# A change to a kernel

A Trainium2 kernel in raw Bass. Each change is traced through the code before it is run; then its result is given, and at the end why.

## The inputs

From the reference program:

~~~python
kernel_name = 'mk_flamingo_gated_d2_seqx_r8_3d45a7'
~~~

The reference program's inputs, by name, type and shape:

~~~text
x: float32 [8, 128, 512]
ctx_4096: float32 [8, 128, 512]
mask_1x1xSxS2_ff0: float32 [1, 1, 128, 128]
g_xattn: float32 [2]
g_ffn: float32 [2]
L0_ffn_W_base: float32 [512, 512]
L0_ffn_b_base: float32 [512]
L0_ffn_W_gate: float32 [8, 512]
L0_ffn_A: float32 [8, 16, 512]
L0_ffn_B: float32 [8, 512, 16]
L1_xattn_Wq: float32 [4096, 512]
L1_xattn_Wk: float32 [1024, 512]
L1_xattn_Wv: float32 [1024, 512]
L1_xattn_Wo: float32 [512, 4096]
L1_xattn_q_norm_w: float32 [128]
L1_xattn_k_norm_w: float32 [128]
L1_ffn_lora_A: float32 [8, 16, 512]
L1_ffn_lora_B: float32 [8, 512, 16]
L1_ffn_W: float32 [512, 512]
L1_ffn_bias: float32 [512]
L1_ffn_lora_weights: float32 [8]
~~~

## The kernel

This version passes the check below. Parts that the changes do not touch are left out, as marked.

~~~python
from contextlib import ExitStack
import concourse.bass as bass
from concourse import mybir
F32 = mybir.dt.float32
F32R = mybir.dt.float32r
ALU = mybir.AluOpType
ACT = mybir.ActivationFunctionType
AX = mybir.AxisListType
P = 128
B = 8
D = 512
CH = D // P
# ... lines 13 to 21 left out
(K_FWD, K_FWD_SW, V_ODD, V_ODD_SW, W_ODD, C_INV1, C_INV2,
 E_INV1, E_INV2, O_INV1, O_INV2, IDENT) = range(12)
N_DFT = 12
def need(eng, sem, value, hold=False):
    if isinstance(value, int) and value <= 0:
        return
    eng.wait_ge(sem, value)
    if hold and not isinstance(value, int):
        eng.nop(nofuse=True)
def cols(start, n):
    return slice(start, start + n) if isinstance(start, int) else bass.ds(start, n)
def flamingo_kernel(nc, x, ctx_n, ctx_t, mask, gates, dft_d, wbase_d, wag_d, bb_d, bcat_d,
                    wq_d, wkv_d, wo_d, qn_d, kn_d, lA_d, lB_d, lw_d, w1_d, b1_d, out):
    with ExitStack() as top:
        def sem(name):
            return top.enter_context(nc.semaphore(name))
        def sb(stack, name, shape, dt=F32):
            return stack.enter_context(nc.sbuf_tensor(name, shape, dt))
        bank = [top.enter_context(nc.psum_tensor(f"bank{i}", [P, 512], F32)) for i in range(8)]
        xres = sb(top, "xres", [P, B * D])
        nT_hi = sb(top, "nT_hi", [P, CH, B * P], F32R)
        nT_lo = sb(top, "nT_lo", [P, CH, B * P], F32R)
        cT_hi = sb(top, "cT_hi", [P, CH, B * P], F32R)
# ... lines 45 to 66 left out
        def first_high(act):
            act.wait_ge(ld_wq[0], 16)
            act.activation(wq_hi[0][:], wq_raw[:, 0, :], ACT.Copy).then_inc(wq_h, 1)
            act.wait_ge(ld_wkv, 16)
            act.activation(wkv_hi[:], wkv_raw[:], ACT.Copy).then_inc(wkv_h, 1)
        def first_low(pool):
            pool.wait_ge(wq_h, 1)
            pool.tensor_tensor(wq_lo[0][:], wq_raw[:, 0, :], wq_hi[0][:].bitcast(F32), ALU.subtract).then_inc(wq_l, 1)
            pool.wait_ge(wkv_h, 1)
            pool.tensor_tensor(wkv_lo[:], wkv_raw[:], wkv_hi[:].bitcast(F32), ALU.subtract).then_inc(wkv_l, 1)
# ... lines 77 to 85 left out
        phase_a(nc, sem, sb, bank, xres, nT_hi, nT_lo, cT_hi, cT_lo, gate, ident, neghalf,
                x, ctx_n, ctx_t, gates, dft_d, wbase_d, wag_d, bb_d, bcat_d, first_weights, first_high, first_low)
        phase_c(nc, sem, sb, bank, xres, nT_hi, nT_lo, cT_hi, cT_lo, gate, ident, neghalf,
# ... lines 89 to 91 left out
def phase_a(nc, sem, sb, bank, xres, nT_hi, nT_lo, cT_hi, cT_lo, gate, ident, neghalf,
            x, ctx_n, ctx_t, gates, dft_d, wbase_d, wag_d, bb_d, bcat_d, first_weights, first_high, first_low):
    with ExitStack() as st:
# ... lines 95 to 97 left out
        ctxt = sb(st, "ctxt", [P, CH, P])
        dft = sb(st, "dft", [P, N_DFT, P])
# ... lines 100 to 103 left out
        wbase = sb(st, "wbase", [P, CH, D])
        wag = sb(st, "wag", [P, CH, ER + E])
        bcat = sb(st, "bcat", [P, D])
        bb = sb(st, "bb", [P, D])
        gates_in = sb(st, "gates_in", [P, 4])
        f_stat = sb(st, "f_stat", [P, 6])
        f_mv = sb(st, "f_mv", [P, 2])
        f_rstd = sb(st, "f_rstd", [P, 1])
        nx = sb(st, "nx", [P, D])
        kf = sb(st, "kf", [P, 4, D])
# ... lines 114 to 131 left out
        h_mv = sb(st, "h_mv", [P, 2])
        h_rstd = sb(st, "h_rstd", [P, 1])
        n1 = sb(st, "n1", [P, D])
        n1T = sb(st, "n1T", [P, CH, P])
# ... lines 136 to 146 left out
        hwT = sb(st, "hwT", [P, P])
        g_stat = sb(st, "g_stat", [P, 6])
        g_mv = sb(st, "g_mv", [P, 2])
        g_rstd = sb(st, "g_rstd", [P, 1])
        n2 = sb(st, "n2", [P, D])
        ld_g = sem("a_gates_loaded")
        CUTS = (0, 1, 3, B)
        ld_x = [sem(f"a_x_loaded{i}") for i in range(3)]
        ld_c = sem("a_ctx_loaded")
        ld_ct = sem("a_ctx_turned_loaded")
# ... lines 157 to 162 left out
        f_stats = sem("a_f_stats")
        f_root = sem("a_f_root")
        f_norm = sem("a_f_norm")
# ... lines 166 to 170 left out
        op_l = sem("a_out_products_low")
        q_fwd = sem("a_q_transformed")
        k_fwd = sem("a_ctx_transformed")
        k_copied = sem("a_ctx_dfts_copied")
# ... lines 175 to 181 left out
        w_copied = sem("a_lag_weights_copied")
        w_fwd = sem("a_lag_weights_transformed")
        o_prod = sem("a_out_products")
        f_out = sem("a_f_out")
        f_added = sem("a_f_added")
        h_stats = sem("a_h_stats")
        h_root = sem("a_h_root")
        h_norm = sem("a_h_norm")
        h_trans = sem("a_h_turned")
        h_copied = sem("a_h_copied")
        h_low = sem("a_router_ready")
        h_step = sem("a_router_steps")
        routed = sem("a_route_weights")
        h_exp = sem("a_router_exp")
        hw_trans = sem("a_hw_turned")
        hw_copied = sem("a_hw_copied")
        h_out = sem("a_h_out")
        h_bias = sem("a_bias_added")
        h_added = sem("a_h_added")
        g_stats = sem("a_g_stats")
        g_root = sem("a_g_root")
        g_norm = sem("a_g_norm")
        g_trans = sem("a_g_turned")
        g_hi = sem("a_g_high")
        g_lo = sem("a_g_low")
        ct_hi = sem("a_ctx_turned_high")
        ct_lo = sem("a_ctx_turned_low")
        PICK = 5
        ROUTE = 7
        def xb(b):
# ... lines 212 to 225 stand in the diff
            def _(sp):
                def load_batches(i):
                    a, z = CUTS[i], CUTS[i + 1]
                    sp.dma_start(xres[:, a * D:z * D].rearrange("p (b d) -> p b d", d=D),
                                 x[a:z].rearrange("b p d -> p b d")).then_inc(ld_x[i], 16)
                def row(d, i):
                    return d[i] if isinstance(i, int) else d[bass.ds(i, 1)].rearrange("a p n -> p (a n)")
                def load_ctx(b):
                    need(sp, cx_l, b)
                    sp.dma_start(ctxn[:], row(ctx_n, b)).then_inc(ld_c, 16)
                def load_turned_ctx(b):
                    need(sp, ct_lo, b)
                    sp.dma_start(ctxt[:].rearrange("p c t -> p (c t)"), row(ctx_t, b)).then_inc(ld_ct, 16)
                load_batches(0)
                load_ctx(0)
                sp.dma_start(dft[:], dft_d[:]).then_inc(ld_dft, 16)
                sp.dma_start(gates_in[:], gates[:]).then_inc(ld_g, 16)
                load_batches(1)
                load_ctx(1)
                sp.dma_start(wag[:], wag_d[:]).then_inc(ld_w[1], 16)
                sp.dma_start(wbase[:], wbase_d[:]).then_inc(ld_w[0], 16)
                sp.dma_start(bb[:], bb_d[:]).then_inc(ld_w[3], 16)
                sp.dma_start(bcat[:], bcat_d[:]).then_inc(ld_w[2], 16)
                load_turned_ctx(0)
                load_batches(2)
                load_ctx(2)
                load_turned_ctx(1)
                first_weights(sp)
                with sp.Fori(3, B) as b:
                    load_ctx(b)
                    load_turned_ctx(b - 1)
                load_turned_ctx(B - 1)
            @block.gpsimd
            def _(pool):
                pool.memset(neghalf[:], -0.5).then_inc(consts, 1)
                pool.memset(ninth[:], NEG).then_inc(consts, 1)
                pool.memset(lg[:], NEG).then_inc(consts, 1)
                pool.memset(two[:], NEG).then_inc(consts, 1)
                pool.wait_ge(consts, 4)
                def inverse_root(stats, root, mv, rstd, n):
                    need(pool, stats, 2 * n + 2, hold=True)
                    pool.tensor_scalar(mv[:, 1:2], mv[:, 1:2], LN_EPS, None, ALU.add).then_inc(root, 1)
                    need(pool, root, 2 * n + 1)
                    pool.tensor_tensor(rstd[:], mv[:, 1:2], neghalf[:, 0:1], ALU.pow).then_inc(root, 1)
                def slot(b):
                    if on(b):
                        need(pool, picked, PICK * b + PICK)
                        need(pool, w_trans, b)
                        pool.tensor_tensor(wlagn[:], wlag[:],
                                           wrec[:].unsqueeze(2).broadcast_to([P, CH, P]),
# ... lines 276 to 299 stand in the diff
                    need(pool, cx_h, b + 1)
                    pool.tensor_tensor(cx_lo[:], ctxn[:], cx_hi[:].bitcast(F32), ALU.subtract).then_inc(cx_l, 1)
                def low_products(b, which):
                    for i in which:
                        need(pool, op_h, 4 * b + i + 1)
                        pool.tensor_tensor(op_lo[:, i, :], op[:, i, :], op_hi[:, i, :].bitcast(F32),
                                           ALU.subtract).then_inc(op_l, 1)
                low_ctx(0)
                inverse_root(f_stats, f_root, f_mv, f_rstd, 0)
                inverse_root(f_stats, f_root, f_mv, f_rstd, 1)
                low_ctx(1)
                pool.wait_ge(bias_gated, 1)
                looped(pool, slot)
            @block.scalar
            def _(act):
                def high_ctx(b):
                    need(act, ld_c, 16 * b + 16)
                    need(act, k_fwd, 4 * b)
                    act.activation(cx_hi[:], ctxn[:], ACT.Copy).then_inc(cx_h, 1)
                def high_products(b, which):
                    need(act, f_out, b)
                    for i in which:
                        need(act, o_prod, 4 * b + i + 1)
                        act.activation(op_hi[:, i, :], op[:, i, :], ACT.Copy).then_inc(op_h, 1)
                def copy_ctx_dfts(b, which):
                    for i in which:
                        if i % 2 == 0:
                            need(act, o_prod, 4 * b + i - 2)
# ... lines 328 to 333 stand in the diff
                            act.activation(elag[:, j, :], bank[0][:, j * P:(j + 1) * P], ACT.Exp,
                                           bias=ntop[:, j:j + 1]).then_inc(e_lag, 1)
                    if on(b - 2):
# ... lines 337 to 369 stand in the diff
                act.wait_ge(ld_dft, 16)
                act.activation(fwd_hi[:], dft[:, K_FWD:K_FWD + 4, :], ACT.Copy).then_inc(dft_h, 1)
                act.activation(inv_hi[:], dft[:, E_INV1:E_INV1 + 4, :], ACT.Copy).then_inc(dft_h, 1)
                act.wait_ge(ld_g, 16)
                act.activation(gate[:], gates_in[:], ACT.Tanh).then_inc(tanhed, 1)
                copy_ctx_dfts(0, range(4))
                high_ctx(1)
                looped(act, slot)
            @block.tensor
            def _(pe):
                pe.wait_ge(ld_dft, 16)
                def three_pass(out, l_hi, l_lo, r_hi, r_lo, start, stop):
                    pe.matmul(out, l_hi, r_hi, start=start, stop=False)
                    pe.matmul(out, l_hi, r_lo, start=False, stop=False)
                    return pe.matmul(out, l_lo, r_hi, start=False, stop=stop)
                def q_transform(b):
                    need(pe, f_norm, b + 1)
                    need(pe, e_lag, CH * b)
                    pe.matmul(bank[0][:], dft[:, K_FWD, :], nx[:], start=True, stop=True).then_inc(q_fwd, 1)
                def ctx_transform(b, i):
                    if i == 0:
                        need(pe, cx_l, b + 1)
                        need(pe, g_lo, b - 3)
# ... lines 393 to 400 stand in the diff
                        for j in range(CH):
                            o = bank[0][:, j * P:(j + 1) * P]
                            pe.matmul(o, prod1[:, j * P:(j + 1) * P], dft[:, C_INV1, :], start=True, stop=False)
# ... lines 404 to 409 stand in the diff
                        for i in range(4):
                            need(pe, op_l, 4 * b - 3 + i)
                            t = three_pass(bank[3][:], inv_hi[:, i, :], inv_lo[:, i, :], op_hi[:, i, :],
                                           op_lo[:, i, :], i == 0, i == 3)
                        t.then_inc(f_out, 1)
                    if on(b - 2):
                        need(pe, h_step, ROUTE * (b - 1))
# ... lines 417 to 440 stand in the diff
                        pe.matmul(bank[3][:], dft[:, K_FWD, :], wT[:], start=True, stop=True).then_inc(w_fwd, 1)
# ... lines 442 to 451 stand in the diff
                        need(pe, h_copied, b)
                        for c in range(CH):
                            t = pe.matmul(bank[7][:, 0:ER + E], n1T[:, c, :], wag[:, c, :],
                                          start=(c == 0), stop=(c == CH - 1))
                        t.then_inc(h_low, 1)
# ... lines 457 to 473 stand in the diff
                    ctx_transform(0, i)
                looped(pe, slot)
            @block.vector
            def _(dve):
                def statistics(b, stat, mv, done):
                    dve.bn_stats(stat[:], xb(b)).then_inc(done, 1)
                    need(dve, done, 2 * b + 1, hold=True)
                    dve.bn_aggr(mv[:], stat[:]).then_inc(done, 1)
                def normalise(dst, b, mv, rstd, root, done):
                    need(dve, root, 2 * b + 2)
                    dve.tensor_scalar(dst[:], xb(b), mv[:, 0:1], rstd[:], ALU.subtract, ALU.mult).then_inc(done, 1)
                def corr_products(b):
                    need(dve, k_copied, 4 * b + 1)
                    need(dve, q_fwd, b + 1)
                    dve.tensor_tensor(prod1[:], bank[0][:], kf[:, 0, :], ALU.mult).then_inc(c_prod, 1)
                    need(dve, k_copied, 4 * b + 2)
                    dve.tensor_tensor(prod2[:], bank[0][:], kf[:, 1, :], ALU.mult).then_inc(c_prod, 1)
                def pick_lags(b):
                    need(dve, corr, b + 1, hold=True)
                    for j in range(CH):
                        t = dve.max(top8[:, j, :], bank[0][:, j * P:(j + 1) * P])
                    t.then_inc(picked, 1)
                    need(dve, picked, PICK * b + 1)
                    dve.tensor_scalar(ntop[:], top8[:, :, 0], -1.0, None, ALU.mult).then_inc(picked, 1)
                    for j in range(CH):
                        t = dve.match_replace(rest8[:, j, :], top8[:, j, :], bank[0][:, j * P:(j + 1) * P], NEG)
                    t.then_inc(picked, 1)
                    need(dve, picked, PICK * b + 3, hold=True)
                    for j in range(CH):
                        t = dve.max(next8[:, j, :], rest8[:, j, :])
# ... lines 504 to 513 left out
                    for j in range(CH):
                        t = dve.scalar_tensor_tensor(wlag[:, j, :], rest9[:, j, :], NEG, elag[:, j, :],
                                                     ALU.is_equal, ALU.mult, accum_out=wsum[:, j:j + 1])
                    t.then_inc(picked, 1)
                    need(dve, picked, PICK * b + 4)
                    dve.reciprocal(wrec[:], wsum[:]).then_inc(picked, 1)
                def route(b):
                    n = ROUTE * b
                    need(dve, h_low, b + 1)
                    dve.tensor_copy(lg[:, 0:E], bank[7][:, ER:ER + E]).then_inc(h_step, 1)
                    need(dve, h_step, n + 1, hold=True)
                    dve.max(lg8[:], lg[:, 0:E]).then_inc(h_step, 1)
                    need(dve, h_step, n + 2)
                    dve.tensor_scalar(nlg[:], lg8[:, 0:1], -1.0, None, ALU.mult).then_inc(h_step, 1)
                    dve.tensor_copy(two[:, 0:2], lg8[:, 0:2]).then_inc(h_step, 1)
                    need(dve, h_step, n + 4, hold=True)
                    dve.match_replace(lgr[:], two[:], lg[:], NEG).then_inc(h_step, 1)
                    need(dve, h_step, n + 5)
                    need(dve, h_exp, b + 1)
                    dve.scalar_tensor_tensor(rw[:], lgr[:, 0:E], NEG, eg[:], ALU.is_equal, ALU.mult,
                                             accum_out=rsum[:]).then_inc(h_step, 1)
                    need(dve, h_step, n + 6)
                    dve.reciprocal(rrec[:], rsum[:]).then_inc(routed, 1)
                    need(dve, routed, 2 * b + 1)
                    dve.tensor_scalar(rwn[:], rw[:], rrec[:], None, ALU.mult).then_inc(routed, 1)
                    need(dve, routed, 2 * b + 2)
                    dve.tensor_tensor(hw[:].rearrange("p (e r) -> p e r", e=E),
                                      bank[7][:, 0:ER].rearrange("p (e r) -> p e r", e=E),
                                      rwn[:].unsqueeze(2).broadcast_to([P, E, R]), ALU.mult).then_inc(h_step, 1)
                def slot(b):
                    if on(b):
                        pick_lags(b)
                    if on(b - 1):
                        need(dve, f_out, b)
                        dve.scalar_tensor_tensor(xb(b - 1), bank[3][:], gate[:, 0:1], xb(b - 1),
# ... lines 549 to 592 stand in the diff
                dve.wait_ge(ld_dft, 16)
                for i, (lo, hi, m) in enumerate(((fwd_lo, fwd_hi, K_FWD), (inv_lo, inv_hi, E_INV1))):
                    dve.wait_ge(dft_h, i + 1)
                    dve.tensor_tensor(lo[:], dft[:, m:m + 4, :], hi[:].bitcast(F32), ALU.subtract).then_inc(dft_l, 1)
                dve.tensor_copy(ident[:], dft[:, IDENT, :]).then_inc(ident_done, 1)
                corr_products(0)
                dve.wait_ge(ld_x[1], 16)
                statistics(1, f_stat, f_mv, f_stats)
                normalise(nx, 1, f_mv, f_rstd, f_root, f_norm)
                dve.wait_ge(tanhed, 1)
                dve.wait_ge(ld_w[3], 16)
                dve.tensor_scalar(bb[:], bb[:], gate[:, 1:2], None, ALU.mult).then_inc(bias_gated, 1)
                looped(dve, slot)
def phase_c(nc, sem, sb, bank, xres, nT_hi, nT_lo, cT_hi, cT_lo, gate, ident, neghalf,
            wq_raw, wo_raw, wkv_raw, maskt, norm_w, ld_wq, ld_wo, ld_wkv, ld_mask, ld_norm,
            wkv_hi, wkv_lo, wq_hi, wq_lo, wkv_h, wkv_l, wq_h, wq_l,
            wq_d, wkv_d, wo_d, lA_d, lB_d, lw_d, w1_d, b1_d, out):
    LAG = 4
    N = G * B
    WQ_SLOT = {2: (0,), 3: (1,), 4: (2,), 5: (3,)}
    WO_SLOT = {1: (0, 1, 2, 3)}
    LOW_SLOT = {0: (0,), 2: (1,), 3: (2, 3)}
    with ExitStack() as st:
        qT_hi = sb(st, "qT_hi", [P, HG, B * P], F32R)
        qT_lo = sb(st, "qT_lo", [P, HG, B * P], F32R)
        kT = sb(st, "kT", [P, B, 2, P], F32R)
        v_hi = sb(st, "v_hi", [P, B * P], F32R)
        v_lo = sb(st, "v_lo", [P, B * P], F32R)
        wq_hi = wq_hi + [sb(st, f"wq_hi{h}", [P, CH * P], F32R) for h in range(1, HG)]
        wq_lo = wq_lo + [sb(st, f"wq_lo{h}", [P, CH * P], F32R) for h in range(1, HG)]
# ... lines 623 to 649 left out
        we_hi, we_lo = cT_hi[:, :, 0:D], cT_lo[:, :, 0:D]
        tT_hi, tT_lo = nT_hi, nT_lo
# ... lines 652 to 714 left out
        def batch(g, s, first):
            b = B * g + s - first if isinstance(g, int) else -1
            return b if 0 <= b < B else None
        def chunk(g, s):
            c = B * g + s - FOLD if isinstance(g, int) else -1
            return c if 0 <= c < CH else None
        def xb(b):
            return xres[:, b * D:(b + 1) * D]
# ... lines 723 to 734 left out
        def on(g, s, ahead):
            return not isinstance(g, int) or 0 <= B * g + s + ahead < N
        def soon(g, s):
            return s == 2 or (isinstance(g, int) and g == 0 and s == 1)
# ... lines 739 to 741 left out
        with nc.Block() as block:
            @block.sync
            def _(sp):
                def row(d, i):
                    return d[i] if isinstance(i, int) else d[bass.ds(i, 1)].rearrange("a p n -> p (a n)")
# ... lines 747 to 774 left out
            def _(pool):
                pool.memset(ones[:], 1.0).then_inc(ones_set, 1)
                def low_wq(g, h):
                    need(pool, wq_h, HG * g + h + 1)
                    pool.tensor_tensor(wq_lo[h][:], wq_raw[:, h, :], wq_hi[h][:].bitcast(F32),
                                       ALU.subtract).then_inc(wq_l, 1)
                def low_wkv(g):
                    need(pool, wkv_h, g + 1)
                    pool.tensor_tensor(wkv_lo[:], wkv_raw[:], wkv_hi[:].bitcast(F32),
                                       ALU.subtract).then_inc(wkv_l, 1)
                def low_wo(g, h):
                    need(pool, wo_h, HG * g + h + 1)
                    pool.tensor_tensor(wo_lo[:, h, :], wo_raw[:, h, :], wo_hi[:, h, :].bitcast(F32),
                                       ALU.subtract).then_inc(wo_l, 1)
                for h in range(1, HG):
                    low_wq(0, h)
                def slot(g, s):
                    n = B * g + s
                    filling = isinstance(g, int) and g < 0
# ... lines 794 to 797 left out
                    if b is not None:
                        pool.wait_ge(coefd, 3)
                        pool.wait_ge(d_norm, b + 1)
                        pool.tensor_tensor(xb(b), xb(b), bg, ALU.add).then_inc(d_bias, 1)
                    if on(g, s, 0):
                        need(pool, recip, n + 1)
                        need(pool, pt_done, n)
                        pool.tensor_tensor(probn[:], prob[:], erec[:].unsqueeze(2).broadcast_to([P, HG, P]),
                                           ALU.mult).then_inc(normed, 1)
                    if on(g, s, LAG):
                        need(pool, k_sq, n + LAG + 1, hold=True)
                        pool.tensor_scalar(kse[:], kss[:], P * RMS_EPS, None, ALU.add).then_inc(k_eps, 1)
# ... lines 810 to 821 left out
                    if b is not None:
                        i = b % 2
                        pool.wait_ge(d_stats, 2 * b + 2)
                        pool.tensor_scalar(d_mv[:, i, 1:2], d_mv[:, i, 1:2], LN_EPS, None,
                                           ALU.add).then_inc(d_root, 1)
# ... lines 827 to 832 left out
                    for c in LOW_SLOT.get(s, ()) if chunk(g, 0) == 0 else ():
                        pool.wait_ge(we_h, c + 1)
                        pool.tensor_tensor(we_lo[:, c, :], w1[:, c, :], we_hi[:, c, :].bitcast(F32),
                                           ALU.subtract).then_inc(we_l, 1)
                loops(pool, slot)
            @block.scalar
            def _(act):
                def high_wq(g, h):
                    need(act, ld_wq[h], 16 * g + 16)
                    need(act, q_done, B * (g - 1) + HG + h + 1)
                    act.activation(wq_hi[h][:], wq_raw[:, h, :], ACT.Copy).then_inc(wq_h, 1)
                def high_wkv(g):
                    need(act, ld_wkv, 16 * g + 16)
                    need(act, kv_done, B * g)
                    act.activation(wkv_hi[:], wkv_raw[:], ACT.Copy).then_inc(wkv_h, 1)
                def high_wo(g, h):
                    need(act, ld_wo[h], 16 * g + 16)
                    need(act, y_done, B * g)
                    act.activation(wo_hi[:, h, :], wo_raw[:, h, :], ACT.Copy).then_inc(wo_h, 1)
# ... lines 852 to 858 left out
                def high_probs(n):
                    need(act, pt_done, n)
                    act.activation(pT_hi[:], pt_bank[:], ACT.Copy).then_inc(p_h, 1)
                for h in range(1, HG):
                    high_wq(0, h)
                def slot(g, s):
                    n = B * g + s
                    filling = isinstance(g, int) and g < 0
# ... lines 867 to 872 left out
                    if b is not None:
                        act.wait_ge(turned, b + 1)
                        act.activation(tT_hi[:, :, b * P:(b + 1) * P], t_bank[:].rearrange("p (c t) -> p c t", c=CH),
                                       ACT.Copy).then_inc(t_h, 1)
                    if on(g, s, LAG):
                        first = 0 if s >= 4 else 4
                        need(act, q_done, n + LAG + 1)
                        act.activation(qT_hi[:, s % HG, first * P:(first + 4) * P], q_bank[:],
                                       ACT.Copy).then_inc(q_h, 1)
                    if on(g, s, LAG - 1):
                        need(act, kt_done, n + LAG)
                        act.activation(kT[:, (s + LAG - 1) % B, 0, :], kt_bank, ACT.Copy,
# ... lines 885 to 894 left out
                    if on(g, s, LAG):
# ... lines 896 to 898 left out
                        act.activation(v_hi[:, at(s, LAG)], kv_bank[:, P:2 * P], ACT.Copy).then_inc(v_h, 1)
                    if on(g, s, -1):
                        need(act, o_done, n)
                        need(act, y_done, n - 1)
                        act.activation(oT_hi[:], o_bank[:], ACT.Copy).then_inc(o_h, 1)
# ... lines 904 to 910 left out
                    if c is not None:
                        act.wait_ge(we_sum, c + 1)
                        act.wait_ge(kv_done, N - LAG)
                        act.activation(we_hi[:, c, :], w1[:, c, :], ACT.Copy).then_inc(we_h, 1)
# ... lines 915 to 917 left out
            def _(pe):
# ... lines 919 to 938 left out
                def project_q(g, s):
# ... lines 940 to 947 left out
                    for c in range(CH):
                        w = slice(c * P, (c + 1) * P)
                        t = three_pass(q_bank[:], wq_hi[h][:, w], wq_lo[h][:, w],
                                       nT_hi[:, c, half], nT_lo[:, c, half], c == 0, c == CH - 1)
# ... lines 952 to 960 left out
                def project_kv(g, s):
# ... lines 962 to 967 left out
                    for c in range(CH):
                        w = slice(c * 2 * P, (c + 1) * 2 * P)
                        t = three_pass(kv_bank[:, 0:2 * P], cT_hi[:, c, at(s, LAG)], cT_lo[:, c, at(s, LAG)],
# ... lines 971 to 1072 left out
            def _(dve):
# ... lines 1074 to 1076 left out
                dve.tensor_scalar(wqk[:], norm_w[:, 0:1], float(P) ** 0.5, None, ALU.mult).then_inc(wqk_done, 1)
                dve.wait_ge(wqk_done, 1)
                dve.tensor_scalar(wqk[:], wqk[:], norm_w[:, 1:2], None, ALU.mult).then_inc(wqk_done, 1)
                dve.wait_ge(wqk_done, 2)
                def slot(g, s):
                    n = B * g + s
                    if chunk(g, s) == 0:
                        dve.wait_ge(ld_d[1], 16)
                        dve.wait_ge(ld_d[2], 16)
                        dve.tensor_scalar(coef[:], lw[:], 2.0, None, ALU.mult).then_inc(coefd, 1)
                        dve.wait_ge(coefd, 1)
                        dve.tensor_scalar(lBc, lBc, coef[:], None, ALU.mult).then_inc(coefd, 1)
                    if on(g, s, 0):
# ... lines 1090 to 1093 left out
                        for part, more in ((1, maskt), (0, None)):
                            for h in range(HG):
                                o = s_banks[h // 2][:, (h % 2 * 2 + part) * P:(h % 2 * 2 + part + 1) * P]
                                t = dve.scalar_tensor_tensor(score[:, h, :], o, rq[:, h, s:s + 1],
                                                             score[:, h, :] if more is None else more[:],
                                                             ALU.mult, ALU.add)
# ... lines 1100 to 1105 left out
                    if b is not None:
# ... lines 1107 to 1112 left out
                        dve.tensor_scalar(n3[i], xb(b), d_mv[:, i, 0:1], d_rstd[:, i:i + 1],
                                          ALU.subtract, ALU.mult).then_inc(d_norm, 1)
                    b = batch(g, s, TURN)
                    if b is not None:
                        dve.wait_ge(t_h, b + 1)
                        dve.tensor_tensor(tT_lo[:, :, b * P:(b + 1) * P],
                                          t_bank[:].rearrange("p (c t) -> p c t", c=CH),
                                          tT_hi[:, :, b * P:(b + 1) * P].bitcast(F32),
                                          ALU.subtract).then_inc(t_l, 1)
                    b = batch(g, s, PROD)
                    if b is not None:
# ... lines 1124 to 1127 left out
                        dve.scalar_tensor_tensor(y[b % 2], f_banks[b % 2][:], gate[:, 3:4], xb(b),
                                                 ALU.mult, ALU.add).then_inc(ysum, 1)
                    if on(g, s, LAG - 1):
                        need(dve, k_h, n + LAG)
                        dve.scalar_tensor_tensor(kT[:, (s + LAG - 1) % B, 1, :], kt_bank, wqk[:],
                                                 kT[:, (s + LAG - 1) % B, 0, :].bitcast(F32),
                                                 ALU.mult, ALU.subtract).then_inc(k_l, 1)
                    if on(g, s, -1) and soon(g, s):
                        low_probs(n)
                    if on(g, s, LAG):
# ... lines 1138 to 1141 left out
                        dve.tensor_tensor(qT_lo[:, s % HG, half], q_bank[:],
                                          qT_hi[:, s % HG, half].bitcast(F32), ALU.subtract).then_inc(q_l, 1)
# ... lines 1144 to 1150 left out
                    if c is not None:
                        dve.wait_ge(ld_d[3], 16)
                        dve.wait_ge(folded, c + 1)
                        dve.tensor_tensor(w1[:, c, :], y_bank[:], w1[:, c, :], ALU.add).then_inc(we_sum, 1)
                        if c == CH - 1:
                            dve.wait_ge(ld_d[4], 16)
                            dve.tensor_scalar(bg, bg, gate[:, 3:4], None, ALU.mult).then_inc(coefd, 1)
                    if on(g, s, LAG):
# ... lines 1159 to 1161 left out
                        dve.tensor_scalar(knat[:], kv_bank[:, 0:P], rk[:], None, ALU.mult).then_inc(k_nat, 1)
                        dve.tensor_tensor(v_lo[:, at(s, LAG)], kv_bank[:, P:2 * P],
                                          v_hi[:, at(s, LAG)].bitcast(F32), ALU.subtract).then_inc(v_l, 1)
                    if on(g, s, LAG):
                        need(dve, ss_done, n + LAG + 1)
                        need(dve, rq_done, n + LAG)
                        dve.tensor_scalar(qss[:], ss_bank, P * RMS_EPS, None, ALU.add).then_inc(ss_out, 1)
                    if on(g, s, -1):
                        need(dve, o_h, n)
                        dve.tensor_tensor(oT_lo[:], o_bank[:], oT_hi[:].bitcast(F32),
                                          ALU.subtract).then_inc(o_l, 1)
                    if on(g, s, -2) and s == 2:
                        add_out(g, s)
                def low_probs(n):
                    need(dve, p_h, n)
                    dve.tensor_tensor(pT_lo[:], pt_bank[:], pT_hi[:].bitcast(F32), ALU.subtract).then_inc(p_l, 1)
# ... lines 1178 to 1181 left out
                def add_out(g, s):
# ... lines 1183 to 1186 left out
                    dve.scalar_tensor_tensor(xb(b), y_bank[:], gate[:, 2:3], xb(b),
                                             ALU.mult, ALU.add).then_inc(y_add, 1)
                    if batch(g, s, STAT) is not None:
# ... lines 1190 to 1193 left out
                        dve.bn_stats(d_stat[:, i, :], xb(b)).then_inc(d_stats, 1)
# ... lines 1195 to 1225 left out
def kernel(**inputs):
# ... lines 1227 to 1234 left out
    laid = {
# ... lines 1236 to 1240 left out
        "dft": dft_constants(),
        "wbase": chunked(a["L0_ffn_W_base"]),
        "wag": np.concatenate([chunked(a["L0_ffn_A"].reshape(ER, D)), chunked(a["L0_ffn_W_gate"])], axis=2),
        "bb": np.broadcast_to(a["L0_ffn_b_base"], (P, D)),
        "bcat": a["L0_ffn_B"].transpose(0, 2, 1).reshape(ER, D),
# ... lines 1246 to 1265 left out
    flamingo_kernel(nc, by["x"], by["ctx_n"], by["ctx_t"], by["mask"], by["gates"], by["dft"], by["wbase"],
                    by["wag"], by["bb"], by["bcat"], by["wq"], by["wkv"], by["wo"], by["qn"], by["kn"],
# ... lines 1268 to 1270 left out
~~~

## The check

Each version is built for the chip and then run in the instruction-level simulator with its race detector on. The run must end, and the outputs must be finite and agree with the reference within bounds. A version can fail by a data race, a semaphore race, a deadlock, NaN or inf, wrong values, a read of memory that it has not written, or a refusal by the build. The simulator fills memory that was never written with NaN and refuses most reads of bytes that still belong to an earlier tile.

## Change 1, to the kernel above

~~~diff
--- before.py
+++ after.py
@@ -212,14 +212,12 @@
             return xres[:, cols(b * D, D)]
         def on(b):
             return not isinstance(b, int) or 0 <= b < B
-        def ending(b):
-            return isinstance(b, int) and b >= B
         def looped(eng, slot):
             for b in range(3):
                 slot(b)
             with eng.Fori(3, B - 2) as b:
                 slot(b)
-            for b in range(B - 2, B + 2):
+            for b in range(B - 2, B + 3):
                 slot(b)
         with nc.Block() as block:
             @block.sync
@@ -276,24 +274,23 @@
                                            ALU.mult).then_inc(w_norm, 1)
                     if on(b - 1):
                         inverse_root(h_stats, h_root, h_mv, h_rstd, b - 1)
-                    if on(b - 2):
-                        inverse_root(g_stats, g_root, g_mv, g_rstd, b - 2)
-                    if on(b):
-                        low_products(b, (0, 1))
                     if on(b + 2):
                         inverse_root(f_stats, f_root, f_mv, f_rstd, b + 2)
-                    if on(b):
-                        low_products(b, (2, 3))
-                    if on(b + 2):
-                        low_ctx(b + 2)
+                    if on(b - 1):
+                        need(pool, h_norm, b)
+                        pool.tensor_tensor(xb(b - 1), xb(b - 1), bb[:], ALU.add).then_inc(h_bias, 1)
                     if on(b):
                         here = cols(b * P, P)
                         need(pool, ct_hi, b + 1)
                         pool.tensor_tensor(cT_lo[:, :, here], ctxt[:], cT_hi[:, :, here].bitcast(F32),
                                            ALU.subtract).then_inc(ct_lo, 1)
-                    if on(b - 1):
-                        need(pool, h_norm, b)
-                        pool.tensor_tensor(xb(b - 1), xb(b - 1), bb[:], ALU.add).then_inc(h_bias, 1)
+                        low_products(b, (0, 1, 2))
+                    if on(b - 2):
+                        inverse_root(g_stats, g_root, g_mv, g_rstd, b - 2)
+                    if on(b):
+                        low_products(b, (3,))
+                    if on(b + 2):
+                        low_ctx(b + 2)
                     if isinstance(b, int) and b == B - 1:
                         first_low(pool)
                 def low_ctx(b):
@@ -328,6 +325,11 @@
                         need(act, k_fwd, 4 * b + i + 1)
                         act.activation(kf[:, i, :], bank[1 + i % 2][:], ACT.Copy).then_inc(k_copied, 1)
                 def slot(b):
+                    if on(b - 3):
+                        need(act, g_trans, b - 2)
+                        act.activation(nT_hi[:, :, cols((b - 3) * P, P)],
+                                       bank[1][:].rearrange("p (c t) -> p c t", c=CH),
+                                       ACT.Copy).then_inc(g_hi, 1)
                     if on(b):
                         need(act, picked, PICK * b + 3)
                         for j in range(CH):
@@ -337,33 +339,27 @@
                         need(act, hw_trans, b - 1)
                         act.activation(hwT[:], bank[5][:, 0:P], ACT.Copy).then_inc(hw_copied, 1)
                     if on(b):
+                        need(act, ld_ct, 16 * b + 16)
+                        act.activation(cT_hi[:, :, cols(b * P, P)], ctxt[:], ACT.Copy).then_inc(ct_hi, 1)
                         need(act, w_trans, b + 1)
                         act.activation(wT[:], bank[4][:], ACT.Copy).then_inc(w_copied, 1)
                     if on(b - 1):
                         need(act, h_trans, b)
                         act.activation(n1T[:].rearrange("p c t -> p (c t)"), bank[5][:],
                                        ACT.Copy).then_inc(h_copied, 1)
+                    if on(b):
+                        high_products(b, (0, 1))
                     if on(b + 1):
                         copy_ctx_dfts(b + 1, (0, 1))
                     if on(b):
-                        high_products(b, (0, 1))
+                        high_products(b, (2, 3))
                     if on(b + 1):
                         copy_ctx_dfts(b + 1, (2, 3))
-                    if on(b):
-                        high_products(b, (2, 3))
+                    if on(b + 2):
+                        high_ctx(b + 2)
                     if on(b - 1):
                         need(act, h_step, ROUTE * (b - 1) + 3)
                         act.activation(eg[:], lg[:, 0:E], ACT.Exp, bias=nlg[:]).then_inc(h_exp, 1)
-                    if on(b - 2):
-                        need(act, g_trans, b - 1)
-                        act.activation(nT_hi[:, :, cols((b - 2) * P, P)],
-                                       bank[1][:].rearrange("p (c t) -> p c t", c=CH),
-                                       ACT.Copy).then_inc(g_hi, 1)
-                    if on(b + 2):
-                        high_ctx(b + 2)
-                    if on(b):
-                        need(act, ld_ct, 16 * b + 16)
-                        act.activation(cT_hi[:, :, cols(b * P, P)], ctxt[:], ACT.Copy).then_inc(ct_hi, 1)
                     if isinstance(b, int) and b == B - 1:
                         first_high(act)
                 high_ctx(0)
@@ -393,8 +389,10 @@
                     need(pe, k_copied, 4 * b + i - 1)
                     three_pass(bank[1 + i % 2][:], fwd_hi[:, i, :], fwd_lo[:, i, :], cx_hi[:], cx_lo[:],
                                True, True).then_inc(k_fwd, 1)
-                def base_product(c, start=False, stop=False):
-                    return pe.matmul(bank[6][:], n1T[:, c, :], wbase[:, c, :], start=start, stop=stop)
+                def base_products(b):
+                    need(pe, h_added, b)
+                    for c in range(CH):
+                        pe.matmul(bank[6][:], n1T[:, c, :], wbase[:, c, :], start=(c == 0), stop=False)
                 def slot(b):
                     if on(b):
                         need(pe, c_prod, 2 * b + 2)
@@ -404,6 +402,13 @@
                             t = pe.matmul(o, prod2[:, j * P:(j + 1) * P], dft[:, C_INV2, :],
                                           start=False, stop=True)
                         t.then_inc(corr, 1)
+                    if on(b - 3):
+                        need(pe, g_norm, b - 2)
+                        need(pe, k_copied, 4 * b + 3 if not isinstance(b, int) else min(4 * b + 3, 4 * B))
+                        for c in range(CH):
+                            t = pe.transpose(bank[1][:, c * P:(c + 1) * P], n2[:, c * P:(c + 1) * P],
+                                             dft[:, IDENT, :])
+                        t.then_inc(g_trans, 1)
                     if on(b - 1):
                         if isinstance(b, int) and b == 1:
                             pe.wait_ge(dft_l, 2)
@@ -417,24 +422,17 @@
                         pe.transpose(bank[5][:, 0:P], hw[:], dft[:, IDENT, :]).then_inc(hw_trans, 1)
                     if on(b + 1):
                         q_transform(b + 1)
-                    if on(b - 2):
-                        if ending(b):
-                            base_product(CH - 1)
-                        need(pe, hw_copied, b - 1)
-                        t = pe.matmul(bank[6][:], hwT[:], bcat[:], start=False, stop=ending(b))
-                        if ending(b):
-                            t.then_inc(h_out, 1)
-                    if on(b + 1):
-                        ctx_transform(b + 1, 0)
-                        ctx_transform(b + 1, 1)
+                    if on(b - 2) and not (isinstance(b, int) and b == B + 1):
+                        base_products(b - 2)
                     if on(b):
                         need(pe, w_norm, b + 1)
                         need(pe, o_prod, 4 * b)
                         for j in range(CH):
                             t = pe.transpose(bank[4][:, j * P:(j + 1) * P], wlagn[:, j, :], dft[:, IDENT, :])
                         t.then_inc(w_trans, 1)
-                    if on(b - 2) and not ending(b):
-                        base_product(CH - 1, stop=True).then_inc(h_out, 1)
+                    if on(b + 1):
+                        ctx_transform(b + 1, 0)
+                        ctx_transform(b + 1, 1)
                     if on(b):
                         need(pe, w_copied, b + 1)
                         need(pe, f_added, b)
@@ -442,10 +440,15 @@
                         pe.matmul(bank[4][:], dft[:, W_ODD, :], wT[:], start=True, stop=True).then_inc(w_fwd, 1)
                     if on(b - 1):
                         need(pe, h_norm, b)
+                        need(pe, hw_copied, b - 1)
                         for c in range(CH):
                             t = pe.transpose(bank[5][:, c * P:(c + 1) * P], n1[:, c * P:(c + 1) * P],
                                              dft[:, IDENT, :])
                         t.then_inc(h_trans, 1)
+                    if on(b - 2):
+                        need(pe, hw_copied, b - 1)
+                        pe.matmul(bank[6][:], hwT[:], bcat[:], start=False, stop=True).then_inc(h_out, 1)
+                    if on(b - 1):
                         if isinstance(b, int) and b == 1:
                             for w in ld_w[0:3]:
                                 pe.wait_ge(w, 16)
@@ -457,17 +460,8 @@
                     if on(b + 1):
                         ctx_transform(b + 1, 2)
                         ctx_transform(b + 1, 3)
-                    if on(b - 2):
-                        need(pe, g_norm, b - 1)
-                        need(pe, k_copied, 4 * b + 7 if not isinstance(b, int) else min(4 * b + 7, 4 * B))
-                        for c in range(CH):
-                            t = pe.transpose(bank[1][:, c * P:(c + 1) * P], n2[:, c * P:(c + 1) * P],
-                                             dft[:, IDENT, :])
-                        t.then_inc(g_trans, 1)
-                    if on(b - 1):
-                        need(pe, h_added, b - 1)
-                        for c in range(CH - 1):
-                            base_product(c, start=(c == 0))
+                    if isinstance(b, int) and b == B:
+                        base_products(B - 1)
                 q_transform(0)
                 pe.wait_ge(dft_l, 1)
                 for i in range(4):
@@ -549,44 +543,42 @@
                                                  ALU.mult, ALU.add).then_inc(f_added, 1)
                         need(dve, f_added, b, hold=True)
                         statistics(b - 1, h_stat, h_mv, h_stats)
+                    if on(b - 3):
+                        need(dve, g_hi, b - 2)
+                        dve.tensor_tensor(nT_lo[:, :, cols((b - 3) * P, P)],
+                                          bank[1][:].rearrange("p (c t) -> p c t", c=CH),
+                                          nT_hi[:, :, cols((b - 3) * P, P)].bitcast(F32),
+                                          ALU.subtract).then_inc(g_lo, 1)
+                    if on(b + 2):
+                        if isinstance(b, int) and b + 2 == CUTS[2]:
+                            dve.wait_ge(ld_x[2], 16)
+                        statistics(b + 2, f_stat, f_mv, f_stats)
+                    if on(b - 1):
+                        normalise(n1, b - 1, h_mv, h_rstd, h_root, h_norm)
+                    if on(b + 2):
+                        need(dve, q_fwd, b + 2)
+                        normalise(nx, b + 2, f_mv, f_rstd, f_root, f_norm)
+                    if on(b):
+                        need(dve, op_l, 4 * b)
+                        need(dve, w_fwd, 2 * b + 1)
+                        dve.tensor_tensor(op[:, 0, :], bank[3][:], kf[:, 0, :], ALU.mult).then_inc(o_prod, 1)
+                        dve.tensor_tensor(op[:, 1, :], bank[3][:], kf[:, 1, :], ALU.mult).then_inc(o_prod, 1)
+                        need(dve, w_fwd, 2 * b + 2)
+                        dve.tensor_tensor(op[:, 2, :], bank[4][:], kf[:, 2, :], ALU.mult).then_inc(o_prod, 1)
+                        dve.tensor_tensor(op[:, 3, :], bank[4][:], kf[:, 3, :], ALU.mult).then_inc(o_prod, 1)
+                    if on(b + 1):
+                        corr_products(b + 1)
                     if on(b - 2):
                         need(dve, h_out, b - 1)
                         need(dve, h_bias, b - 1)
                         dve.scalar_tensor_tensor(xb(b - 2), bank[6][:], gate[:, 1:2], xb(b - 2),
                                                  ALU.mult, ALU.add).then_inc(h_added, 1)
-                    if on(b - 1):
-                        normalise(n1, b - 1, h_mv, h_rstd, h_root, h_norm)
-                    if on(b):
-                        need(dve, op_l, 4 * b)
-                        need(dve, w_fwd, 2 * b + 1)
-                        dve.tensor_tensor(op[:, 0, :], bank[3][:], kf[:, 0, :], ALU.mult).then_inc(o_prod, 1)
-                        dve.tensor_tensor(op[:, 1, :], bank[3][:], kf[:, 1, :], ALU.mult).then_inc(o_prod, 1)
-                    if on(b - 2):
                         need(dve, h_added, b - 1, hold=True)
                         statistics(b - 2, g_stat, g_mv, g_stats)
-                    if on(b):
-                        need(dve, w_fwd, 2 * b + 2)
-                        dve.tensor_tensor(op[:, 2, :], bank[4][:], kf[:, 2, :], ALU.mult).then_inc(o_prod, 1)
-                        dve.tensor_tensor(op[:, 3, :], bank[4][:], kf[:, 3, :], ALU.mult).then_inc(o_prod, 1)
+                    if on(b - 1):
+                        route(b - 1)
                     if on(b - 2):
                         normalise(n2, b - 2, g_mv, g_rstd, g_root, g_norm)
-                    if on(b + 1):
-                        corr_products(b + 1)
-                    if on(b + 2):
-                        if isinstance(b, int) and b + 2 == CUTS[2]:
-                            dve.wait_ge(ld_x[2], 16)
-                        statistics(b + 2, f_stat, f_mv, f_stats)
-                    if on(b - 1):
-                        route(b - 1)
-                    if on(b + 2):
-                        need(dve, q_fwd, b + 2)
-                        normalise(nx, b + 2, f_mv, f_rstd, f_root, f_norm)
-                    if on(b - 2):
-                        need(dve, g_hi, b - 1)
-                        dve.tensor_tensor(nT_lo[:, :, cols((b - 2) * P, P)],
-                                          bank[1][:].rearrange("p (c t) -> p c t", c=CH),
-                                          nT_hi[:, :, cols((b - 2) * P, P)].bitcast(F32),
-                                          ALU.subtract).then_inc(g_lo, 1)
                 dve.wait_ge(ld_x[0], 16)
                 statistics(0, f_stat, f_mv, f_stats)
                 normalise(nx, 0, f_mv, f_rstd, f_root, f_norm)
~~~

### Trace

1. Diff in order.
- `looped` tail runs b=B-2..B+2 (6..10); `ending` is removed.
- Pool: order is now h root, f root, bias add, `cT_lo`, low products 0–2, g root, low product 3, `low_ctx(b + 2)`.
- ACT: `nT_hi` moves to the slot head, for b-3. `cT_hi` goes before `wT`, products 0,1 before DFT copies 0,1, and `high_ctx` before the router Exp.
- PE: `base_products` does all four into bank 6. The g transposes (bank 1) move up for b-3. `w_trans` (bank 4) precedes ctx transforms 0,1. The h transposes (bank 5) gain a `hw_copied` wait. The `hwT` matmul goes last into bank 6.
- DVE: `nT_lo` moves to b-3; f statistics and nx move up; h_added, g statistics and n2 move down.
- No buffer, shape or operand kind changes.

2. Do the slot bounds cover every batch? `on(b - 3)` is false for 0,1,2. The Fori 3..5 gives batches 0..2, and ints 6..10 give 3..7: eight in all. In the Fori `on` is always true, and b+2 reaches at most 7. At b=10 only the b-3 parts run. `g_trans` reaches 8, and ACT's wait `b - 2` there is 8.

3. Bank 1. In slot b PE writes the n2 transposes after `k_copied` 4b+3, so the i=2 transform of batch b has been copied out (b=3: 15; b=8..10: min gives 32, the total). ACT waits `g_trans, b - 2`, DVE waits `g_hi, b - 2`, and the next bank 1 write, `ctx_transform(b + 1, 0)`, waits `g_lo` (b+1)-3 = b-2. In slots 8..10 no ctx transform stands between turns. Can slot 9's transposes overtake slot 8's `nT_lo` read? They wait `g_norm` 7, from slot 8's n2, queued behind that `nT_lo` on VectorE, whose queue is strict FIFO as the Trainium skill's PSUM page states. Closed by `need(pe, g_norm, b - 2)`.

4. n2 reuse: slot b's `normalise(n2, b - 2, ...)` overwrites what PE reads for b-3. DVE earlier in that slot passed `need(dve, g_hi, b - 2)`, which follows `g_trans` b-2. Ordered.

5. Bank 6. `base_products(b - 2)` waits `h_added` b-2, so batch b-3 has been read out. Its first matmul has start=True, the rest and the `hwT` matmul start=False; nothing else in `phase_a` starts a group in bank 6. Slot 8: products for batch 6, `hwT` for 6 with `h_out` 7, then `base_products(B - 1)` waits `h_added` 7, which DVE gives in slot 8 after `h_out` 7. Slot 9 skips the products and adds `hwT` for batch 7: `h_out` 8. Each batch gets four products plus one, with no doubling.

6. Does n1T still hold the right batch? At slot b's products it holds b-2; ACT overwrites it after `h_trans` b, issued later on PE, and matmuls complete in program order per the TensorE page. At the end of slot 8 it holds batch 7, and `h_copied` 8 was waited before the router product. wbase and bcat were awaited in slot 1 (`ld_w[0:3]`), before first use in slot 2.

7. Bank 5: `hw` goes to columns 0:P, ACT copies it, then the n1 transposes overwrite. The old `hw_copied` wait stood earlier in PE's slot; now `need(pe, hw_copied, b - 1)` is directly before the transposes. At b=1 it is zero and nothing is pending. The next slot's `hw` transpose follows `h_copied`. hwT is rewritten only after a `hw_trans` queued behind its last matmul.

8. Banks 0, 3, 4, 7. Bank 0: corr waits `c_prod`, q waits `e_lag`. Bank 4 transposes wait `o_prod` 4b, and the later products wait `w_copied`. Bank 3: `c_prod` 2b+2 (in slot 8 `g_norm` b-2) implies the earlier bank 3 products were read; w_fwd waits `f_added` b. Bank 7 is rewritten after `h_step` 7(b-1). All remain.

9. kf: ACT writes kf[0] for b+1 after `o_prod` 4b+2 and kf[2] after 4b+4; corr reads precede on DVE. DVE reads kf[2], kf[3] of batch b after w_fwd, which follows `w_copied` b+1, issued by ACT after the previous slot's copies. op is rewritten after `op_l` 4b; op_hi after `f_out` b.

10. Deadlock, middle trip b=4. PE: corr (`c_prod` 10, slot 3); `g_norm` 2 (slot 3), `k_copied` 19 (slot 3); `op_l` 16 (slot 3); `h_step` 21 (slot 3). q waits `f_norm` 6 (slot 3) and `e_lag` 5·CH, from ACT after `g_trans` 2 and DVE's picks. Base waits `h_added` 2 (slot 3). `w_norm` 5 needs Pool's first item, fed by picks. ctx 0,1 wait `cx_l` 6 (Pool, slot 3) and `g_lo` 2, from DVE after f_added. Then `w_copied` 5, behind ACT's cT_hi only; w_fwd 9,10.

11. Does ACT's n1T copy before products hang? It needs `h_trans` 4, behind `h_norm` 4, which DVE gives before its op products; Pool's h root needs only h_stats. nx needs q_fwd 6, already past on PE, and the f root, which Pool runs directly after the h root. Closed.

12. Pool: low product 2 waits `op_h` 19. ACT reaches that after DFT copies 0,1 (`k_fwd` 21,22, PE before w_fwd). PE's ctx 2 waits `k_copied` 21, given by ACT after products 0,1. The g root then waits g_stats 6 from DVE, behind corr (`k_copied` 22), `h_out` 3 (PE before ctx 2) and `h_bias` 3 (slot 3). No arrow returns to low product 3. Next `route(3)` needs `h_exp` 4; ACT first runs `high_ctx(6)`, needing `k_fwd` 24 and ld_c 112. PE gives the first without the router; the load needs `cx_l` 6.

13. Does SP's fixed order fit the earlier cT_hi? `load_turned_ctx(4)` comes after `load_ctx(5)` (`cx_l` 5, slot 2) and needs `ct_lo` 4 (slot 3). First trip: turned ctx 0 follows `load_ctx(1)`, which needs `cx_l` 1 from the preamble. Turned ctx 1 needs `ct_lo` 1 from slot 0. Satisfied.

14. xres: the bias add waits `h_norm` b, after DVE's stats and n1 reads; h_added waits `h_bias` b-1. Batch 3's f statistics still wait `ld_x[2]` at b=1. g_mv is rewritten only after the previous n2, whose root wait covers Pool. n1 reuse is covered by `h_low` in the previous route.

15. Drain. Slot 9: `h_step` 56, `h_out` 8, g_stats 16, n2 for 7. Slot 10: `g_norm` 8, `g_hi`, `g_lo` 8. Counter increments keep one source each in the moved code. Lines 504–513 are left out, but the change does not touch them.

16. Forecast: nothing found fails. The riskiest new access is the b-3 transposition into bank 1 between ctx transforms, closed by `need(pe, g_lo, b - 3)` and the `k_copied` 4b+3 wait. A pass is expected.

Verdict before the run: it passes the check (chance of passing: 90 in 100).

### Result

The version passed the check.

## Why change 1 passed

A near version failed with a data race:

~~~text
PsumBankConflict: PSUM bank conflict (core 0): PE WRITE(bank5) and the earlier Activation READ(bank5) both use PSUM bank 5, partitions 0-31, and nothing orders them: the earlier instruction is Activation instruction #152 and engine PE is only synchronized with Activation instructions through #151.
Prior Instruction I-659 : ACT Activation wait:S[a_hw_turned]>=7 out=[dt.float32@hwT_set:[[128, 128], [1, 128]]] in=[dt.float32@bank5_set:[[512, 128], [1, 128]], 0, 1, 0] func=ActivationFunctionType.Copy  update:S[a_hw_copied]++1
[cut]
~~~

From that version to this one:

~~~diff
--- before.py
+++ after.py
@@ -441,4 +441,5 @@
                     if on(b - 1):
                         need(pe, h_norm, b)
+                        need(pe, hw_copied, b - 1)
                         for c in range(CH):
                             t = pe.transpose(bank[5][:, c * P:(c + 1) * P], n1[:, c * P:(c + 1) * P],
~~~

The easiest place to break is bank 5. In slot b, PE turns `hw` of batch b-2 into `bank[5][:, 0:P]`, ACT copies it to `hwT`, and PE then transposes `n1` over the same bank. The change moves the `hwT` matmul, with its `need(pe, hw_copied, b - 1)`, behind those transposes. A second such wait directly before them keeps the order.

The near version lacks only that added line. Its message names the Activation copy waiting for `a_hw_turned` at least 7, which is batch 6 in slot 8, and a PE write to bank 5 that nothing orders after it.

In slots 2 to 7 another wait would cover the pair: ACT issues the `hwT` copy before the `wT` copy, and PE waits `need(pe, w_copied, b + 1)` before the transposes. In slot 8 `on(b)` is false, so that wait is gone. `need(pe, h_norm, b)` is a DVE signal and does not carry this ACT read.

The rule, from the message and the Trainium skill's page on PSUM: two engines on one bank and quadrant need an ordering. By that page a real overlap on the chip raises an error and corrupts reads (not run).

The trace in hindsight. The forecast was right. Step 7 decided it: it found the old `hw_copied` wait gone from its place and the new one "directly before the transposes". It did not note that only slot 8 depends on that line.

Step 10 is false in "behind ACT's cT_hi only": before the `wT` copy ACT also issues, in the same slot, the `hwT` copy, which waits `hw_trans` 3 at b=4. PE signals that before `q_transform(5)`, so no cycle arises. That order is what covers bank 5 in slots 2 to 7.

Step 16 put the greatest risk in bank 1; the near run shows a bank 5 hazard. The pass settles the deadlock doubts of steps 10 to 13 in the simulator only.

To carry over. When a wait moves later with its matmul past another write to the same PSUM bank, check that write in the drain slots too, where a guard such as `on(b)` removes the waits that cover it in the middle slots.
